# A change to a kernel

A Trainium2 kernel in raw Bass. Each change is traced through the code before it is run; then its result is given, and at the end why.

## The inputs

From the reference program:

~~~python
kernel_name = 'mk_vit_tower_postln_d1_tok_img256_r4_00addf'
~~~

The reference program's inputs, by name, type and shape:

~~~text
x: float32 [4, 64, 128, 64]
L0_tok_W: float32 [64, 1152]
L0_attn_Wq: float32 [64, 64]
L0_attn_bq: float32 [64]
L0_attn_Wk: float32 [64, 64]
L0_attn_bk: float32 [64]
L0_attn_Wv: float32 [64, 64]
L0_attn_bv: float32 [64]
L0_attn_Wo: float32 [64, 64]
L0_attn_bo: float32 [64]
L0_ffn_sW1: float32 [64, 64]
L0_ffn_sb1: float32 [64]
L0_ffn_sW2: float32 [64, 128]
L0_ffn_sb2: float32 [128]
L0_ffn_sW3: float32 [128, 64]
L0_ffn_sb3: float32 [64]
L0_ffn_eW1: float32 [4, 64, 128]
L0_ffn_eb1: float32 [4, 128]
L0_ffn_eW2: float32 [4, 128, 64]
L0_ffn_eb2: float32 [4, 64]
L0_ffn_eW3: float32 [4, 64, 64]
L0_ffn_eb3: float32 [4, 64]
L0_ffn_gW: float32 [64, 4]
L0_ffn_gb: float32 [4]
~~~

## The kernel

This version passes the check below. Parts that the changes do not touch are left out, as marked.

~~~python
from contextlib import ExitStack
import concourse.bass as bass
from concourse import mybir
F32 = mybir.dt.float32
BF16 = mybir.dt.bfloat16
ALU = mybir.AluOpType
ACT = mybir.ActivationFunctionType
AX = mybir.AxisListType
B, C, T, V = 4, 64, 128, 64
PATCH, STRIDE, NPATCH = 16, 8, 16
RF = PATCH + 2
CG = 4
N = V * NPATCH
D, H, DH = 64, 4, 16
NT = N // 128
HALF = N // 2
E = 4
SCALE = float(DH) ** -0.5
CLIP = 10000.0
EPS = 1e-5
TERMS_Q = (0, 1, 2, 0, 1, 0)
TERMS_K = (2, 1, 0, 1, 0, 0)
RUNS = ((0, 3), (3, 5), (5, 6))
KS = 16 * len(TERMS_Q)
KM = KS + 3
KW = 96
# ... lines 27 to 32 left out
    PACK[_name] = (_rows, _at, _cols)
    _at += _cols
PACK_COLS = _at
TOKEN_COLS = PACK["wqk"][1]
STAGES = H * NT
T23_AT, TURN_OUTPUT_AT, OUTPUT_AT, R1T_AT, VAR1_AT, NORM1_AT, H1T_AT = 3, 4, 5, 6, 7, 8, 9
TOKENS_AT = {7: (0, 4), 8: (4, 8)}
CLIP_AT, QK_AT, LOGITS_AT, V_AT = 9, 10, 11, 12
SHARE_AT, RANK_AT, CHOOSE_AT, GATES_AT = 12, 13, 14, 15
WEIGH_AT = {19: 0, 25: 1}
LAST_AT, R2T_AT, T01_AT, VAR2_AT, NORM2_AT = 26, 27, 28, 29, 30
FFN_STEPS = [("s1", 0), ("s1", 1)] + [(k, ch) for ch in range(2) for k in ("e0", "e1", "e2", "e3", "s2", "p0", "p1")]
STEP_STAGES = (10, 10, 11, 12, 13, 14, 15, 16, 17, 18, 19, 20, 21, 22, 23, 24)
FFN_AT = {_s: [k for k, at in zip(FFN_STEPS, STEP_STAGES) if at == _s] for _s in range(STAGES)}
assert FFN_AT[LOGITS_AT]
AHEAD1 = 8
def _head_tiles(who, h):
    return [(who, "sm", h, m, c) for m in range(NT) for c in range(2)]
_n0, _n1 = _head_tiles("n", 0), _head_tiles("n", 1)[:AHEAD1]
NEXT_MAX = _n0[2:] + _n1[:2] + [("n", "t", 0)] + _n1[2:]
# ... lines 53 to 56 left out
FIRST_MAX = _n0[:2] + NEXT_MAX
COUNTS = (3, 3, 2, 2, 2, 2, 2, 2, 2, 2, 2, 2, 2, 2, 2, 2, 2, 2, 2, 2, 2, 2, 3, 2, 3, 2, 2, 2, 2, 2, 2, 2)
BESIDE = {}
for _s in range(STAGES):
    BESIDE[_s], _line = _line[:COUNTS[_s]], _line[COUNTS[_s]:]
assert not _line
SM_SEQ, R_SEQ = [], []
for _s in range(STAGES):
    SM_SEQ += BESIDE[_s] + ([("n", "qk", 0), ("n", "qk", 1)] if _s == QK_AT else [])
    R_SEQ += [("a", "st", _s, c) for c in range(2)] + [("p", *k) for k in FFN_AT.get(_s, ())]
    R_SEQ += [("p", "l3")] if _s == LAST_AT else []
_of_stage = (("p", "t23", T23_AT), ("p", "aot", TURN_OUTPUT_AT), ("p", "wo", OUTPUT_AT), ("p", "r1t", R1T_AT),
             ("p", "h1t", H1T_AT), ("p", "gt", GATES_AT), ("p", "r2t", R2T_AT), ("p", "gl", LOGITS_AT),
             ("n", "tok", min(TOKENS_AT)), ("n", "v", V_AT), ("a", "t01", T01_AT))
M_SEQ = [e[:2] for e in sorted(_of_stage, key=lambda e: e[2])]
PROLOGUE = {"sm": [("n", "qk", 0), ("n", "qk", 1)] + FIRST_MAX, "r": [], "m": [("n", "tok"), ("n", "v")]}
SEQ = {"sm": SM_SEQ, "r": R_SEQ, "m": M_SEQ}
assert len(SM_SEQ) % 2 == 0 and len(R_SEQ) % 3 == 0
class Turn:
    def __init__(self, p, a, n, kind):
        self.p, self.a, self.n, self.kind = p, a, n, kind
        have = [k for k, v in (("p", p), ("a", a), ("n", n)) if v is not None]
        self.seq = PROLOGUE if kind == "prologue" else {r: [e for e in q if e[0] in have] for r, q in SEQ.items()}
        self.start = {}
        for r, q in SEQ.items():
# ... lines 82 to 85 left out
            self.start[r] = {"prologue": 0, "first": first, "loop": second, "last": last, "epilogue": after}[kind]
    def bank(self, ring, key, banks):
        return (self.start[ring] + self.seq[ring].index(key)) % banks
    def uses(self, ring, key=None):
        n = self.start[ring] + (self.seq[ring].index(key) if key else 0)
        return n + len(SEQ[ring]) * self.p if self.kind == "loop" else n
def run_turns(engine, turn):
    turn(Turn(None, 0, 1, "first"))
    with engine.Fori(0, B - 2) as b:
        turn(Turn(b, b + 1, b + 2, "loop"))
    turn(Turn(B - 2, B - 1, None, "last"))
    turn(Turn(B - 1, None, None, "epilogue"))
PROLOGUE_TURN = Turn(None, None, 0, "prologue")
DVE_STEPS = 32
NPT = 4
def vit_layer(nc, x, pack, out):
    with ExitStack() as ctx:
        def sb(name, shape, dt=F32):
            return ctx.enter_context(nc.sbuf_tensor(name, shape, dt))
        def sem(name):
            return ctx.enter_context(nc.semaphore(name))
        banks = [ctx.enter_context(nc.psum_tensor(f"bank{i}", [128, 512], F32)) for i in range(8)]
        sm_bank, r_bank, ot_bank, m_bank = banks[0:2], banks[2:5], banks[5:7], banks[7]
        m_bf = m_bank[:, :].bitcast(BF16)
        qk_dram = nc.dram_tensor("qk_dram", (2, 3 * DH, H * N), BF16)
        mx_dram = nc.dram_tensor("mx_dram", (H, NT, 3, 128), BF16)
        gate_dram = nc.dram_tensor("gate_dram", (E, N), F32)
        pk = sb("pk", [128, PACK_COLS])
        def w(name, r0=0, r1=None):
            rows, at, cols = PACK[name]
            return pk[r0:rows if r1 is None else r1, at:at + cols]
        ident = w("ident")
        ident_bf = sb("ident_bf", [128, 128], BF16)
        mt = sb("mt", [64, CG * 16 * PATCH])
        wtok = sb("wtok", [128, 8, 64])
        xs = sb("xs", [128, NPATCH + 1, 4 * V])
        raw = sb("raw", [128, N])
        vst = sb("vst", [128, NT, D])
        comb = sb("comb", [128, N])
        hc = sb("hc", [KW, N])
        vv = sb("vv", [128, NT, H, 32])
# ... lines 127 to 135 left out
        osb = sb("osb", [128, H, 256])
# ... lines 137 to 167 left out
        token_packed = sem("token_packed")
        packed, x_in, stack01_in, stack23_in, mrow_out, mrow_in = (
            sem(n) for n in ("packed", "x_in", "stack01_in", "stack23_in", "mrow_out", "mrow_in"))
        parts_out, gate_out, gate_in, y_out = (sem(n) for n in ("parts_out", "gate_out", "gate_in", "y_out"))
        ones_set, ident_set, mt_full, mt_read, wt_full, wt_read, pool_set = (
            sem(n) for n in ("ones_set", "ident_set", "mt_full", "mt_read", "wt_full", "wt_read", "pool_set"))
        sm_full, sm_free, r_full, r_free, m_full = (sem(n) for n in ("sm_full", "sm_free", "r_full", "r_free", "m_full"))
        res_done, p1_done, rest_done, p2_done, p3_done = (
            sem(n) for n in ("res_done", "p1_done", "rest_done", "p2_done", "p3_done"))
        raw_done, hc_done, pv_done, osb_done, ao_done = (
            sem(n) for n in ("raw_done", "hc_done", "pv_done", "osb_done", "ao_done"))
        max_done, mpart_done, comb_done, r1_done = (sem(n) for n in ("max_done", "mpart_done", "comb_done", "r1_done"))
        xc_done, sq_done, var_done, rstd_done, h1_done, h1t_done, y_done = (
            sem(n) for n in ("xc_done", "sq_done", "var_done", "rstd_done", "h1_done", "h1t_done", "y_done"))
        logits_done, val_done, vv_done = (sem(n) for n in ("logits_done", "val_done", "vv_done"))
        gl_done, gd_done, ge_done, gu_done, gw_done, gwt_done, e2g_done = (
            sem(n) for n in ("gl_done", "gd_done", "ge_done", "gu_done", "gw_done", "gwt_done", "e2g_done"))
        dve_step = sem("dve_step")
        block = ctx.enter_context(nc.Block())
        x_v = x.rearrange("b c (n g j) v -> b g c n (j v)", n=NPATCH, g=2, j=4)
        x_last = x[:, :, T - 1, :]
        out_v = out.rearrange("b (v g i) o -> b g v (i o)", v=V, g=2, i=NT)
        @block.sync
        def _(sp):
            def load_x(b):
                for g in range(2):
                    sp.dma_start(xs[64 * g:64 * g + 64, 0:NPATCH, :], x_v[b, g]).then_inc(x_in, 16)
                    for j in range(4):
                        sp.dma_start(xs[64 * g:64 * g + 64, NPATCH, V * j:V * j + V], x_last[b]).then_inc(x_in, 16)
            def parts_to_dram(b, first=False):
                if not first:
                    sp.wait_ge(stack23_in, 96 * b)
                for part, done in enumerate((p1_done, p2_done, p3_done)):
                    sp.wait_ge(done, 2 * b + 2)
                    for side in range(2):
                        place = (2 - part if side else part) * DH
                        sp.dma_start(qk_dram[side, place:place + DH, :].rearrange("d (h n) -> (d h) n", h=H),
                                     parts[64 * side:64 * side + 64, part, :]).then_inc(parts_out, 16)
            def stacks(b, h0):
                sp.wait_ge(parts_out, 96 * (b + 1))
                for side, dst in enumerate((qst, kst)):
                    for t0, t1 in RUNS:
                        r0 = DH * (2 - TERMS_K[t0] if side else TERMS_Q[t0])
                        arrived = stack23_in if h0 else stack01_in
                        sp.dma_start(dst[DH * t0:DH * t1, h0:h0 + 2, :].rearrange("p h n -> p (h n)"),
                                     qk_dram[side, r0:r0 + DH * (t1 - t0), N * h0:N * h0 + 2 * N]).then_inc(arrived, 16)
            def max_rows(b, h):
                sp.wait_ge(mpart_done, H * b + h + 1)
                sp.dma_start(mx_dram[h], mpart[:, h % 2, :, :]).then_inc(mrow_out, 16)
                sp.wait_ge(mrow_out, 16 * (H * b + h + 1))
                sp.dma_start(qst[KS:KM, h, :].rearrange("p (j n) -> p j n", j=NT),
                             mx_dram[h].rearrange("j t n -> t j n")).then_inc(mrow_in, 16)
            def gates(b):
                sp.wait_ge(gwt_done, b + 1)
                sp.dma_start(gate_dram.ap().rearrange("e (i n) -> (e i) n", i=NT), gwt[:, :]).then_inc(gate_out, 16)
                sp.wait_ge(gate_out, 16 * (b + 1))
                for e in range(E):
                    sp.dma_start(wgb[64 * (e % 2):64 * (e % 2) + 64, e // 2, :],
                                 gate_dram[e:e + 1, :].to_broadcast([64, N])).then_inc(gate_in, 16)
                sp.dma_start(h1t[KW:KW + E, :], gate_dram.ap()).then_inc(gate_in, 16)
            def store(b):
                sp.wait_ge(y_done, b + 1)
                for g in range(2):
                    sp.dma_start(out_v[b, g], y[64 * g:64 * g + 64, :, :].rearrange("p i o -> p (i o)")).then_inc(y_out, 16)
            def turn(t):
                p, a, n = t.p, t.a, t.n
                if p is not None and a is not None:
                    sp.wait_ge(r_full, t.uses("r"))
                    stacks(a, 2)
                if n is not None:
                    sp.wait_ge(raw_done, 2 * a + 2)
                    load_x(n)
                if a is not None:
# ... lines 241 to 266 left out
        def _(pool):
            for n, (dst, value) in enumerate((
                    (hc[64:KW, :], 0.0), (h1t[64:KW, :], 0.0), (s1o[64:KW, :, :], 0.0),
                    (hc[64:65, :], 1.0), (h1t[64:65, :], 1.0), (s1o[64:65, :, :], 1.0), (vv[:, :, :, 16:32], 1.0),
                    (kst[KS:KM, :, :], 1.0), (halfpow[:, :], -0.5))):
                if n:
                    pool.wait_ge(pool_set, n)
                pool.memset(dst, value).then_inc(pool_set, 1)
            pool.wait_ge(pool_set, 9)
            pool.memset(zero[:, :], 0.0).then_inc(rstd_done, 1)
            pool.wait_ge(rstd_done, 1)
            def third_parts(b, first=False):
                if not first:
                    pool.wait_ge(res_done, b)
                for c in range(2):
                    s = slice(c * HALF, (c + 1) * HALF)
                    pool.wait_ge(p2_done, 2 * b + c + 1)
                    pool.tensor_tensor(parts[:, 2, s], rest[:, s], parts[:, 1, s], ALU.subtract).then_inc(p3_done, 1)
            def rstd(n):
                pool.wait_ge(var_done, n + 1)
                pool.tensor_tensor(st[:, 4, :], st[:, 3, :], halfpow[:, :], ALU.pow).then_inc(rstd_done, 1)
            def turn(t):
                p, a, n = t.p, t.a, t.n
                if a is not None:
                    if p is not None:
                        pool.wait_ge(rstd_done, 2 * p + 1)
                        pool.wait_ge(pv_done, H * NT * a)
                    pool.wait_ge(val_done, a + 1)
                    kept = vst[:, :, :].rearrange("p i (h d) -> p (i h) d", d=DH)
                    pool.tensor_tensor(vv[:, :, :, 0:DH].rearrange("p i h d -> p (i h) d"), kept,
                                       zero[:, :].unsqueeze(2).to_broadcast([128, NT * H, DH]),
                                       ALU.subtract).then_inc(vv_done, 1)
                    if p is not None:
                        pool.wait_ge(m_full, t.uses("m", ("p", "wo")) + 1)
                    pool.wait_ge(raw_done, 2 * a + 2)
                    pool.wait_ge(vv_done, a + 1)
                    pool.tensor_tensor(comb[64:128, :], raw[64:128, :], zero[64:128, 0:1].to_broadcast([64, N]),
                                       ALU.subtract).then_inc(res_done, 1)
                if p is not None:
                    if a is not None:
                        pool.wait_ge(res_done, a + 1)
                    rstd(2 * p)
                if n is not None:
                    if p is not None:
                        pool.wait_ge(rstd_done, 2 * p + 2)
                    third_parts(n)
                if p is not None:
                    pool.wait_ge(rstd_done, 2 * p + 2)
                    if n is not None:
                        pool.wait_ge(p3_done, 2 * n + 2)
                    rstd(2 * p + 1)
            third_parts(0, first=True)
            run_turns(pool, turn)
        @block.tensor
        def _(pe):
            def sm_slot(t, key):
                pe.wait_ge(sm_free, t.uses("sm", key) + 1)
                return sm_bank[t.bank("sm", key, 2)]
            def r_slot(t, key):
                pe.wait_ge(r_free, t.uses("r", key) + 1)
                return r_bank[t.bank("r", key, 3)]
            m_read = {"t01": (ao_done, 4, 2), "t23": (ao_done, 4, 4), "aot": (comb_done, 2, 2), "wo": (r1_done, 1, 1),
                      "r1t": (xc_done, 2, 1), "h1t": (h1t_done, 2, 2), "gl": (gl_done, 1, 1), "gt": (gwt_done, 1, 1),
                      "r2t": (xc_done, 2, 2), "tok": (raw_done, 2, 2), "v": (val_done, 1, 1)}
            def m_slot(t, key):
                at = t.seq["m"].index(key)
                if at:
                    who, name = t.seq["m"][at - 1]
                    x = {"p": t.p, "a": t.a, "n": t.n}[who]
                elif t.kind == "prologue":
                    return
                elif t.kind == "first":
                    name, x = "v", 0
                else:
                    name, x = "t01", t.p
                done, per, offset = m_read[name]
                pe.wait_ge(done, per * x + offset)
            def setup():
                pe.wait_ge(token_packed, 16)
                for g in range(16):
                    mm = pe.matmul(ot_bank[g // 8][0:64, 64 * (g % 8):64 * (g % 8) + 64],
                                   w("wt")[:, 64 * g:64 * g + 64], w("dft"), start=True, stop=True)
                mm.then_inc(mt_full, 1)
                pe.wait_ge(mt_read, 4)
                for kt in range(8):
                    mm = pe.transpose(m_bank[:, 64 * kt:64 * kt + 64], mt[:, 128 * kt:128 * kt + 128], ident[0:64, 0:64])
                mm.then_inc(wt_full, 1)
                pe.wait_ge(wt_read, 1)
                pe.wait_ge(ident_set, 1)
                pe.wait_ge(pool_set, 9)
            def tokens(t, k0=0, k1=8):
                if k0 == 0:
                    m_slot(t, ("n", "tok"))
                    pe.wait_ge(x_in, 160 * (t.n + 1))
                for kt in range(k0, k1):
                    for nn in range(2):
                        n0 = 8 * nn + kt // 4
                        mm = pe.matmul(m_bank[64 * nn:64 * nn + 64, :], wtok[:, kt, :],
                                       xs[:, n0:n0 + 8, V * (kt % 4):V * (kt % 4) + V],
                                       start=(kt == 0), stop=(kt == 7))
                if k1 == 8:
                    mm.then_inc(m_full, 1)
            def project_qk(t):
                pe.wait_ge(hc_done, 2 * t.n + 2)
                for c in range(2):
                    bank = sm_slot(t, ("n", "qk", c))
                    pe.matmul(bank[:, :], w("wqk"), hc[:, c * HALF:(c + 1) * HALF],
                              start=True, stop=True).then_inc(sm_full, 1)
            def project_v(t):
                m_slot(t, ("n", "v"))
                for i in range(NT):
                    mm = pe.matmul(m_bank[:, D * i:D * i + D], hc[:, 128 * i:128 * i + 128], w("wv"), start=True, stop=True)
                mm.then_inc(m_full, 1)
            def maxima(t, keys):
                for key in keys:
                    if key not in t.seq["sm"]:
                        continue
                    x = t.n if key[0] == "n" else t.a
                    bank = sm_slot(t, key)
                    if key[1] == "t":
                        pe.wait_ge(max_done, H * x + key[2] + 1)
                        pe.transpose(bank[0:NT, 0:128], ngm[:, key[2], :], ident).then_inc(sm_full, 1)
                        continue
                    h, m, c = key[2:]
                    if (h, m, c) == (0, 0, 0):
                        pe.wait_ge(stack01_in, 96 * (x + 1))
                    if (h, m, c) == (2, 0, 0):
                        pe.wait_ge(stack23_in, 96 * (x + 1))
                    pe.matmul(bank[:, :], qst[0:KS, h, 128 * m:128 * m + 128], kst[0:KS, h, c * HALF:(c + 1) * HALF],
                              start=True, stop=True).then_inc(sm_full, 1)
            def scores(t, s):
                h, m = s // NT, s % NT
                if m == 0:
                    pe.wait_ge(mrow_in, 16 * (H * t.a + h + 1))
                for c in range(2):
                    bank = r_slot(t, ("a", "st", s, c))
                    pe.matmul(bank[:, :], kst[0:KM, h, 128 * m:128 * m + 128], qst[0:KM, h, c * HALF:(c + 1) * HALF],
                              start=True, stop=True).then_inc(r_full, 1)
            def weigh(t, b, h, m):
                if b is t.p:
                    pe.wait_ge(r_free, t.uses("r") - 2 * (NT - 1 - m) + 3)
                else:
                    pe.wait_ge(r_free, t.uses("r", ("a", "st", NT * h + m, 1)) + 4)
                if m == 0:
                    if t.p is not None or h >= 2:
                        pe.wait_ge(osb_done, H * b + h - 1)
                    if h == 0:
                        pe.wait_ge(vv_done, b + 1)
                for j in range(4):
                    mm = pe.matmul(ot_bank[h % 2][32 * j:32 * j + 32, 0:256], vv[:, m, h, :],
                                   pt[:, m % NPT, 256 * j:256 * j + 256], start=(m == 0), stop=(m == NT - 1),
                                   tile_position=(0, 32 * j))
                mm.then_inc(pv_done, 1)
            def turn_heads(t, who, pair):
                b = t.p if who == "p" else t.a
                m_slot(t, (who, ("t01", "t23")[pair]))
                pe.wait_ge(osb_done, H * b + 2 * pair + 2)
                for n in range(4):
                    mm = pe.transpose(m_bank[:, 128 * n:128 * n + 128],
                                      osb[:, 2 * pair + n // 2, 128 * (n % 2):128 * (n % 2) + 128], ident)
                mm.then_inc(m_full, 1)
            def turn_output(t):
                m_slot(t, ("p", "aot"))
                pe.wait_ge(ao_done, 4 * t.p + 4)
                for i in range(NT // 2):
                    mm = pe.transpose(m_bf[:, 128 * i:128 * i + 128],
                                      ao[:, 2 * i:2 * i + 2, :].rearrange("p a o -> p (a o)"), ident_bf[:, :])
                mm.then_inc(m_full, 1)
            def output(t):
                m_slot(t, ("p", "wo"))
                pe.wait_ge(res_done, t.p + 1)
                for c in range(2):
                    mm = pe.matmul(m_bank[64 * c:64 * c + 64, :], w("wo"), comb[:, c * HALF:(c + 1) * HALF],
                                   start=True, stop=True)
                mm.then_inc(m_full, 1)
            def turn_residual(t, name, src):
                m_slot(t, ("p", name))
                if name == "r1t":
                    pe.wait_ge(r1_done, t.p + 1)
                else:
                    pe.wait_ge(r_free, t.uses("r", ("p", "l3")) + 4)
                for c in range(4):
                    mm = pe.transpose(m_bank[:, 128 * c:128 * c + 128], src[:, 128 * c:128 * c + 128], ident)
                mm.then_inc(m_full, 1)
            def turn_h1(t):
                m_slot(t, ("p", "h1t"))
                pe.wait_ge(h1_done, t.p + 1)
                for c in range(4):
                    mm = pe.transpose(m_bank[:, 128 * c:128 * c + 128],
                                      h1[:, 2 * c:2 * c + 2, :].rearrange("p a o -> p (a o)"), ident)
                mm.then_inc(m_full, 1)
            def turn_logits(t):
                for i in range(NT):
                    mm = pe.transpose(m_bank[:, E * i:E * i + E], logits[:, 128 * i:128 * i + 128], ident[0:E, 0:E])
                mm.then_inc(m_full, 1)
            def turn_gates(t):
                m_slot(t, ("p", "gt"))
                pe.wait_ge(gw_done, t.p + 1)
                pe.transpose(m_bank[0:E * NT, 0:128], gw[:, :, :].rearrange("p e i -> p (e i)"), ident).then_inc(m_full, 1)
            def ffn_step(t, kind, ch):
# ... lines 467 to 479 left out
                else:
                    for k in range(2):
                        e = 2 * int(kind[1]) + k
                        mm = pe.matmul(bank[64 * k:64 * k + 64, :], w("e2")[:, 64 * e:64 * e + 64], e1o[:, ch, e, :],
                                       start=True, stop=True)
                mm.then_inc(r_full, 1)
            def last_layer(t):
                bank = r_slot(t, ("p", "l3"))
                pe.wait_ge(gate_in, 80 * (t.p + 1))
                pe.wait_ge(r_free, t.uses("r", ("p", "s2", 1)) + 4)
                for k in range(4):
                    if k == 2:
                        pe.wait_ge(e2g_done, 4 * t.p + 4)
                    for ch in range(2):
                        lhs = (w("w3"), w("s3"), w("e3")[:, 0:64], w("e3")[:, 64:128])[k]
                        rhs = (h1t[:, ch * HALF:(ch + 1) * HALF], s2o[:, ch, :], e2g[:, ch, 0, :], e2g[:, ch, 1, :])[k]
                        mm = pe.matmul(bank[64 * ch:64 * ch + 64, :], lhs, rhs, start=(k == 0), stop=(k == 3))
                mm.then_inc(r_full, 1)
            def of_p(t, s):
                if s == T23_AT:
                    turn_heads(t, "p", 1)
                if s == TURN_OUTPUT_AT:
                    turn_output(t)
                if s == OUTPUT_AT:
                    output(t)
                if s == R1T_AT:
                    turn_residual(t, "r1t", r1)
                if s == H1T_AT:
                    turn_h1(t)
                if s == GATES_AT:
                    turn_gates(t)
                if s == R2T_AT:
                    turn_residual(t, "r2t", r2)
            def turn(t):
                for s in range(STAGES):
# ... lines 515 to 525 left out
                        if s == LOGITS_AT:
                            turn_logits(t)
                        if s == LAST_AT:
                            last_layer(t)
                    maxima(t, BESIDE[s][1:2])
                    if t.n is not None:
                        if s in TOKENS_AT:
                            tokens(t, *TOKENS_AT[s])
                        if s == V_AT:
                            project_v(t)
                    if s % NT == 1 and s > NT:
                        weigh(t, t.a, s // NT - 1, NT - 2) if t.a is not None else None
                        weigh(t, t.a, s // NT - 1, NT - 1) if t.a is not None else None
                    if s == 1 and t.p is not None:
# ... lines 540 to 552 left out
            project_v(PROLOGUE_TURN)
            maxima(PROLOGUE_TURN, FIRST_MAX)
            run_turns(pe, turn)
        @block.scalar
        def _(act):
            def raw_tokens(t):
                act.wait_ge(m_full, t.uses("m", ("n", "tok")) + 1)
                if t.a is not None:
                    act.wait_ge(res_done, t.a + 1)
                    act.wait_ge(hc_done, 2 * t.a + 2)
                for nn in range(2):
                    dst = raw[64:128, :].rearrange("p (i g v) -> p g i v", g=2, v=V)[:, nn]
                    act.activation(dst, m_bank[64 * nn:64 * nn + 64, :].rearrange("p (i v) -> p i v", v=V),
                                   ACT.Copy).then_inc(raw_done, 1)
            def first_parts(t):
                for c in range(2):
                    act.wait_ge(sm_full, t.uses("sm", ("n", "qk", c)) + 1)
                    bank = sm_bank[t.bank("sm", ("n", "qk", c), 2)]
                    act.activation(parts[:, 0, c * HALF:(c + 1) * HALF], bank[:, :], ACT.Copy).then_inc(p1_done, 1)
            def exponentials(t, s):
                for c in range(2):
                    if t.p is not None or s >= NPT:
                        act.wait_ge(pv_done, H * NT * t.a + s - NPT + 1)
                    key = ("a", "st", s, c)
                    act.wait_ge(r_full, t.uses("r", key) + 1)
                    act.activation(pt[:, s % NPT, c * HALF:(c + 1) * HALF], r_bank[t.bank("r", key, 3)][:, :], ACT.Exp,
                                   scale=SCALE).then_inc(r_free, 1)
            def turned_output(t):
                act.wait_ge(m_full, t.uses("m", ("p", "aot")) + 1)
                for k in range(2):
                    act.activation(comb[0:64, :].rearrange("p (i k n) -> p k i n", k=2, n=128)[:, k],
                                   m_bf[64 * k:64 * k + 64, 0:HALF].rearrange("p (i n) -> p i n", n=128),
                                   ACT.Copy).then_inc(comb_done, 1)
            def projected(t):
                act.wait_ge(m_full, t.uses("m", ("p", "wo")) + 1)
                act.activation(r1[:, :], m_bank[:, :], ACT.Identity, bias=w("bo")).then_inc(r1_done, 1)
            def squares(n):
                act.wait_ge(xc_done, n + 1)
                act.activation(sq[:, :, :], xc[:, :, :], ACT.Square).then_inc(sq_done, 1)
            def turned_h1(t):
                act.wait_ge(m_full, t.uses("m", ("p", "h1t")) + 1)
                for g in range(2):
                    act.activation(h1t[0:64, g * HALF:(g + 1) * HALF], m_bank[64 * g:64 * g + 64, :],
                                   ACT.Copy).then_inc(h1t_done, 1)
            def ffn_step(t, kind, ch):
                key = ("p", kind, ch)
                act.wait_ge(r_full, t.uses("r", key) + 1)
                bank = r_bank[t.bank("r", key, 3)]
                if kind == "s1":
                    dst, src, bias = s1o[0:64, ch, :], bank[0:64, :], 0.0
                    act.activation(logits[:, ch * HALF:(ch + 1) * HALF], bank[64:64 + E, :],
                                   ACT.Copy).then_inc(logits_done, 1)
                elif kind[0] == "e":
                    dst, src, bias = e1o[:, ch, int(kind[1]), :], bank[:, :], 0.0
                elif kind == "s2":
                    dst, src, bias = s2o[:, ch, :], bank[:, :], 0.0
                else:
                    k = int(kind[1])
                    dst, src, bias = e2o[:, ch, k, :], bank[:, :], w("eb2")[:, k:k + 1]
                act.activation(dst, src, ACT.Relu, bias=bias).then_inc(r_free, 1)
            def of_p(t, s):
                p = t.p
                for kind, ch in FFN_AT.get(s, ()):
                    ffn_step(t, kind, ch)
                if s == TURN_OUTPUT_AT:
                    turned_output(t)
                if s == OUTPUT_AT:
                    projected(t)
                if s == R1T_AT:
                    squares(2 * p)
                if s == H1T_AT:
                    turned_h1(t)
                if s == LOGITS_AT:
                    act.wait_ge(gd_done, 2 * p + 1)
                    act.activation(ge[:, :, :], gd[:, :, :], ACT.Exp).then_inc(ge_done, 1)
                if s == SHARE_AT:
                    act.wait_ge(gd_done, 2 * p + 2)
                    act.activation(gu[:, :, :], gd[:, :, :], ACT.Exp).then_inc(gu_done, 1)
                if s == GATES_AT:
                    act.wait_ge(m_full, t.uses("m", ("p", "gt")) + 1)
                    act.activation(gwt[:, :], m_bank[0:E * NT, 0:128], ACT.Copy).then_inc(gwt_done, 1)
                if s == LAST_AT:
                    key = ("p", "l3")
                    act.wait_ge(r_full, t.uses("r", key) + 1)
                    act.activation(r2[:, :], r_bank[t.bank("r", key, 3)][:, :], ACT.Copy).then_inc(r_free, 1)
                if s == R2T_AT:
                    squares(2 * p + 1)
            def turn(t):
                for s in range(STAGES):
                    if t.a is not None:
                        exponentials(t, s)
                    if t.p is not None:
                        of_p(t, s)
                    if t.n is not None:
                        if s == max(TOKENS_AT):
                            raw_tokens(t)
                        if s == QK_AT:
                            first_parts(t)
            act.wait_ge(packed, 16)
            raw_tokens(PROLOGUE_TURN)
            first_parts(PROLOGUE_TURN)
            run_turns(act, turn)
        @block.vector
        def _(dve):
            taken = [0, 0, 0]
            def step(ins):
                taken[1] += 1
                ins.then_inc(dve_step, 1)
                dve.wait_ge(dve_step, DVE_STEPS * taken[2] + (taken[0] + taken[1]))
            def setup():
                dve.memset(later[:, :, 0:1], 3.0).then_inc(sm_free, 2)
                dve.memset(later[:, :, 1:2], 2.0).then_inc(r_free, 3)
                dve.memset(later[:, :, 2:3], 1.0).then_inc(y_out, 1)
                step(dve.memset(later[:, :, 3:4], 0.0))
                dve.wait_ge(token_packed, 16)
                dve.tensor_copy(ident_bf[:, :], ident).then_inc(ident_set, 1)
                dve.wait_ge(mt_full, 1)
                for k in range(2):
                    src = ot_bank[k][0:64, :].rearrange("o (c k g j) -> o k j g c", k=2, g=2, j=4)
                    dst = mt[:, :].rearrange("o (k j g c) -> o k j g c", k=2, j=4, g=2)
                    for half in range(2):
                        dve.tensor_copy(dst[:, half, :, :, 32 * k:32 * k + 32], src[:, half]).then_inc(mt_read, 1)
                dve.wait_ge(wt_full, 1)
                dve.tensor_copy(wtok[:, :, :].rearrange("p k o -> p (k o)"), m_bank[:, :]).then_inc(wt_read, 1)
                dve.wait_ge(pool_set, 9)
            def clip(t):
                dve.wait_ge(raw_done, 2 * t.n + 2)
                for c in range(2):
                    s = slice(c * HALF, (c + 1) * HALF)
                    dve.tensor_scalar(hc[0:64, s], raw[64:128, s], CLIP, -CLIP, ALU.min, ALU.max).then_inc(hc_done, 1)
            def rest_of(t, c):
                s = slice(c * HALF, (c + 1) * HALF)
                key = ("n", "qk", c)
                dve.wait_ge(p1_done, 2 * t.n + c + 1)
                dve.tensor_tensor(rest[:, s], sm_bank[t.bank("sm", key, 2)][:, :], parts[:, 0, s],
                                  ALU.subtract).then_inc(sm_free, 1)
                dve.wait_ge(sm_free, t.uses("sm", key) + 3)
                dve.tensor_copy(parts[:, 1, s], rest[:, s]).then_inc(p2_done, 1)
            def values(t):
                dve.wait_ge(m_full, t.uses("m", ("n", "v")) + 1)
                dve.tensor_copy(vst[:, :, :].rearrange("p i d -> p (i d)"), m_bank[:, :]).then_inc(val_done, 1)
            def max_tile(t, key):
                h, m, c = key[2:]
                dve.wait_ge(sm_full, t.uses("sm", key) + 1)
                dve.tensor_reduce(mx2[:, h, m, c:c + 1], sm_bank[t.bank("sm", key, 2)][:, :], AX.X, ALU.max).then_inc(sm_free, 1)
                if (m, c) == (NT - 1, 1):
                    dve.wait_ge(sm_free, t.uses("sm", key) + 3)
                    dve.tensor_reduce(ngm[:, h, :], mx2[:, h, :, :], AX.X, ALU.max, negate=True).then_inc(max_done, 1)
            def split_max(t, key):
                h = key[2]
                bank = sm_bank[t.bank("sm", key, 2)][0:NT, 0:128]
                dve.wait_ge(sm_full, t.uses("sm", key) + 1)
                step(dve.tensor_copy(mpart[:, h % 2, 0, :], bank))
                dve.tensor_tensor(mrest[:, :], bank, mpart[:, h % 2, 0, :], ALU.subtract).then_inc(sm_free, 1)
                dve.wait_ge(sm_free, t.uses("sm", key) + 3)
                step(dve.tensor_copy(mpart[:, h % 2, 1, :], mrest[:, :]))
                dve.tensor_tensor(mpart[:, h % 2, 2, :], mrest[:, :], mpart[:, h % 2, 1, :],
                                  ALU.subtract).then_inc(mpart_done, 1)
            def maxima(t, keys):
                for key in keys:
                    if key in t.seq["sm"]:
                        (split_max if key[1] == "t" else max_tile)(t, key)
            def head_out(b, h):
                dve.wait_ge(pv_done, H * NT * b + NT * (h + 1))
                dve.tensor_copy(osb[:, h, :], ot_bank[h % 2][:, 0:256]).then_inc(osb_done, 1)
            def divide(t, who, p):
                b = t.p if who == "p" else t.a
                dve.wait_ge(m_full, t.uses("m", (who, ("t01", "t23")[p])) + 1)
                turned = m_bank[:, :].rearrange("p (k a j d) -> p k a j d", k=2, a=2, j=4)
                step(dve.reciprocal(rec[:, p, :, :].rearrange("p k n -> p (k n)"),
                                       m_bank[:, :].rearrange("p (n d) -> p n d", d=32)[:, :, DH]))
                for k in range(2):
                    h = 2 * p + k
                    dst = ao[:, :, DH * h:DH * h + DH].rearrange("p (j a) d -> p a j d", a=2)
                    dve.tensor_tensor(dst, turned[:, k, :, :, 0:DH],
                                      rec[:, p, k, :].rearrange("p (a j) -> p a j", a=2).unsqueeze(3)
                                      .to_broadcast([128, 2, 4, DH]), ALU.mult).then_inc(ao_done, 1)
            def spread(v):
                return v.unsqueeze(2).to_broadcast([128, NT, D])
            def centre(t, name):
                dve.wait_ge(m_full, t.uses("m", ("p", name)) + 1)
                r = m_bank[:, :].rearrange("p (g o) -> p g o", o=D)
                step(dve.tensor_reduce(st[:, 0, :], r, AX.X, ALU.add))
                dve.scalar_tensor_tensor(out=xc[:, :, :], in0=spread(st[:, 0, :]), scalar=-1.0 / D, in1=r,
                                         op0=ALU.mult, op1=ALU.add).then_inc(xc_done, 1)
            def variance(n):
                dve.wait_ge(sq_done, n + 1)
                step(dve.tensor_reduce(st[:, 2, :], sq[:, :, :], AX.X, ALU.add))
                dve.tensor_scalar(st[:, 3, :], st[:, 2, :], 1.0 / D, EPS, ALU.mult, ALU.add).then_inc(var_done, 1)
            def first_norm(b):
                dve.wait_ge(rstd_done, 2 * b + 2)
                dve.tensor_tensor(h1[:, :, :], xc[:, :, :], spread(st[:, 4, :]), ALU.mult).then_inc(h1_done, 1)
            def second_norm(b):
                dve.wait_ge(rstd_done, 2 * b + 3)
                dve.wait_ge(y_out, 32 * b + 1)
                dve.tensor_tensor(y[:, :, :].rearrange("p (a c) o -> p c a o", a=2),
                                  xc[:, :, :].rearrange("p (c a) o -> p c a o", a=2),
                                  st[:, 4, :].rearrange("p (c a) -> p c a", a=2).unsqueeze(3)
                                  .to_broadcast([128, 4, 2, D]), ALU.mult).then_inc(y_done, 1)
            def over(v):
                return v.unsqueeze(2).to_broadcast([128, NT, E])
            def less_maximum(t):
                b = t.p
                dve.wait_ge(m_full, t.uses("m", ("p", "gl")) + 1)
                dve.tensor_copy(gl[:, :, :].rearrange("p i e -> p (i e)"), m_bank[:, 0:NT * E]).then_inc(gl_done, 1)
                dve.wait_ge(gl_done, b + 1)
                step(dve.tensor_reduce(gs[:, 0, :], gl[:, :, :], AX.X, ALU.max))
                dve.tensor_tensor(gd[:, :, :], gl[:, :, :], over(gs[:, 0, :]), ALU.subtract).then_inc(gd_done, 1)
            def shares(b):
                dve.wait_ge(ge_done, b + 1)
                step(dve.tensor_reduce(gs[:, 1, :], ge[:, :, :], AX.X, ALU.add))
                step(dve.reciprocal(gs[:, 2, :], gs[:, 1, :]))
                step(dve.tensor_tensor(gp[:, :, :], ge[:, :, :], over(gs[:, 2, :]), ALU.mult))
                step(dve.tensor_reduce(gs[:, 3, :], gp[:, :, :], AX.X, ALU.max))
                dve.tensor_tensor(gd[:, :, :], gp[:, :, :], over(gs[:, 3, :]), ALU.subtract).then_inc(gd_done, 1)
# ... lines 768 to 787 left out
            def weigh_experts(t, ch):
# ... lines 789 to 791 left out
                for k in range(2):
                    dve.wait_ge(r_free, t.uses("r", ("p", f"p{k}", ch)) + 4)
                    dve.tensor_tensor(e2g[:, ch, k, :], e2o[:, ch, k, :], wgb[:, k, ch * HALF:(ch + 1) * HALF],
                                      ALU.mult).then_inc(e2g_done, 1)
            def of_p(t, s):
                p = t.p
                if s == 2:
                    head_out(p, H - 1)
                if s == T23_AT:
                    divide(t, "p", 1)
                if s == R1T_AT:
                    centre(t, "r1t")
                if s == VAR1_AT:
                    variance(2 * p)
                if s == NORM1_AT:
                    first_norm(p)
                if s == LOGITS_AT:
                    less_maximum(t)
                if s == SHARE_AT:
                    shares(p)
                if s == RANK_AT:
                    rank_gates()
                if s == CHOOSE_AT:
                    choose(p)
                if s in WEIGH_AT:
                    weigh_experts(t, WEIGH_AT[s])
                if s == R2T_AT:
                    centre(t, "r2t")
                if s == VAR2_AT:
                    variance(2 * p + 1)
                if s == NORM2_AT:
                    second_norm(p)
            def turn(t):
                taken[:] = taken[0] + taken[1], 0, (t.p if t.kind == "loop" else 0)
                if t.kind == "last":
                    taken[0] += DVE_STEPS * (B - 3)
                for s in range(STAGES):
                    if t.p is not None:
                        of_p(t, s)
                    if t.n is not None and s == CLIP_AT:
                        clip(t)
                    maxima(t, BESIDE[s])
                    if s % NT == 2 and s > NT and t.a is not None:
                        head_out(t.a, s // NT - 1)
                    if t.n is not None:
                        if s == QK_AT:
                            rest_of(t, 0)
                            rest_of(t, 1)
                        if s == V_AT:
                            values(t)
                    if s == T01_AT and t.a is not None:
# ... lines 843 to 854 left out
    def put(name, value, r0=0, c0=0):
        value = np.asarray(value)
        at = PACK[name][1]
        pack[r0:r0 + value.shape[0], at + c0:at + c0 + value.shape[1]] = value
# ... lines 859 to 888 left out
    tok = a["L0_tok_W"].reshape(D, RF, C // CG, CG)
# ... lines 890 to 893 left out
def kernel(**inputs):
# ... lines 895 to 900 left out
    args = [nc.dram_tensor(n, v.shape, mybir.dt.from_np(v.dtype), kind="ExternalInput").ap() for n, v in arrays.items()]
    out = nc.dram_tensor("out", (B, N, D), F32, kind="ExternalOutput").ap()
# ... lines 903 to 906 left out
~~~

## The check

Each version is built for the chip and then run in the instruction-level simulator with its race detector on. The run must end, and the outputs must be finite and agree with the reference within bounds. A version can fail by a data race, a semaphore race, a deadlock, NaN or inf, wrong values, a read of memory that it has not written, or a refusal by the build. The simulator fills memory that was never written with NaN and refuses most reads of bytes that still belong to an earlier tile.

## Change 1, to the kernel above

~~~diff
--- before.py
+++ after.py
@@ -36,7 +36,7 @@
 TOKEN_COLS = PACK["wqk"][1]
 STAGES = H * NT
 T23_AT, TURN_OUTPUT_AT, OUTPUT_AT, R1T_AT, VAR1_AT, NORM1_AT, H1T_AT = 3, 4, 5, 6, 7, 8, 9
-TOKENS_AT = {7: (0, 4), 8: (4, 8)}
+TOKEN_STAGES = (7, 7, 7, 7, 8, 8, 8, 8)
 CLIP_AT, QK_AT, LOGITS_AT, V_AT = 9, 10, 11, 12
 SHARE_AT, RANK_AT, CHOOSE_AT, GATES_AT = 12, 13, 14, 15
 WEIGH_AT = {19: 0, 25: 1}
@@ -67,9 +67,9 @@
     R_SEQ += [("p", "l3")] if _s == LAST_AT else []
 _of_stage = (("p", "t23", T23_AT), ("p", "aot", TURN_OUTPUT_AT), ("p", "wo", OUTPUT_AT), ("p", "r1t", R1T_AT),
              ("p", "h1t", H1T_AT), ("p", "gt", GATES_AT), ("p", "r2t", R2T_AT), ("p", "gl", LOGITS_AT),
-             ("n", "tok", min(TOKENS_AT)), ("n", "v", V_AT), ("a", "t01", T01_AT))
+             ("a", "t01", T01_AT))
 M_SEQ = [e[:2] for e in sorted(_of_stage, key=lambda e: e[2])]
-PROLOGUE = {"sm": [("n", "qk", 0), ("n", "qk", 1)] + FIRST_MAX, "r": [], "m": [("n", "tok"), ("n", "v")]}
+PROLOGUE = {"sm": [("n", "qk", 0), ("n", "qk", 1)] + FIRST_MAX, "r": [], "m": []}
 SEQ = {"sm": SM_SEQ, "r": R_SEQ, "m": M_SEQ}
 assert len(SM_SEQ) % 2 == 0 and len(R_SEQ) % 3 == 0
 class Turn:
@@ -105,7 +105,7 @@
         def sem(name):
             return ctx.enter_context(nc.semaphore(name))
         banks = [ctx.enter_context(nc.psum_tensor(f"bank{i}", [128, 512], F32)) for i in range(8)]
-        sm_bank, r_bank, ot_bank, m_bank = banks[0:2], banks[2:5], banks[5:7], banks[7]
+        sm_bank, r_bank, ot_bank, token_bank, m_bank = banks[0:2], banks[2:5], banks[5], banks[6], banks[7]
         m_bf = m_bank[:, :].bitcast(BF16)
         qk_dram = nc.dram_tensor("qk_dram", (2, 3 * DH, H * N), BF16)
         mx_dram = nc.dram_tensor("mx_dram", (H, NT, 3, 128), BF16)
@@ -179,6 +179,7 @@
         max_done, mpart_done, comb_done, r1_done = (sem(n) for n in ("max_done", "mpart_done", "comb_done", "r1_done"))
         xc_done, sq_done, var_done, rstd_done, h1_done, h1t_done, y_done = (
             sem(n) for n in ("xc_done", "sq_done", "var_done", "rstd_done", "h1_done", "h1t_done", "y_done"))
+        token_full = sem("token_full")
         logits_done, val_done, vv_done = (sem(n) for n in ("logits_done", "val_done", "vv_done"))
         gl_done, gd_done, ge_done, gu_done, gw_done, gwt_done, e2g_done = (
             sem(n) for n in ("gl_done", "gd_done", "ge_done", "gu_done", "gw_done", "gwt_done", "e2g_done"))
@@ -192,8 +193,8 @@
             def load_x(b):
                 for g in range(2):
                     sp.dma_start(xs[64 * g:64 * g + 64, 0:NPATCH, :], x_v[b, g]).then_inc(x_in, 16)
-                    for j in range(4):
-                        sp.dma_start(xs[64 * g:64 * g + 64, NPATCH, V * j:V * j + V], x_last[b]).then_inc(x_in, 16)
+                    sp.dma_start(xs[64 * g:64 * g + 64, NPATCH, :].rearrange("p (j v) -> p j v", j=4),
+                                 x_last[b].unsqueeze(1).to_broadcast([64, 4, V])).then_inc(x_in, 16)
             def parts_to_dram(b, first=False):
                 if not first:
                     sp.wait_ge(stack23_in, 96 * b)
@@ -327,16 +328,14 @@
                 return r_bank[t.bank("r", key, 3)]
             m_read = {"t01": (ao_done, 4, 2), "t23": (ao_done, 4, 4), "aot": (comb_done, 2, 2), "wo": (r1_done, 1, 1),
                       "r1t": (xc_done, 2, 1), "h1t": (h1t_done, 2, 2), "gl": (gl_done, 1, 1), "gt": (gwt_done, 1, 1),
-                      "r2t": (xc_done, 2, 2), "tok": (raw_done, 2, 2), "v": (val_done, 1, 1)}
+                      "r2t": (xc_done, 2, 2)}
             def m_slot(t, key):
                 at = t.seq["m"].index(key)
                 if at:
                     who, name = t.seq["m"][at - 1]
                     x = {"p": t.p, "a": t.a, "n": t.n}[who]
-                elif t.kind == "prologue":
+                elif t.kind == "first":
                     return
-                elif t.kind == "first":
-                    name, x = "v", 0
                 else:
                     name, x = "t01", t.p
                 done, per, offset = m_read[name]
@@ -344,7 +343,7 @@
             def setup():
                 pe.wait_ge(token_packed, 16)
                 for g in range(16):
-                    mm = pe.matmul(ot_bank[g // 8][0:64, 64 * (g % 8):64 * (g % 8) + 64],
+                    mm = pe.matmul((ot_bank, token_bank)[g // 8][0:64, 64 * (g % 8):64 * (g % 8) + 64],
                                    w("wt")[:, 64 * g:64 * g + 64], w("dft"), start=True, stop=True)
                 mm.then_inc(mt_full, 1)
                 pe.wait_ge(mt_read, 4)
@@ -356,16 +355,17 @@
                 pe.wait_ge(pool_set, 9)
             def tokens(t, k0=0, k1=8):
                 if k0 == 0:
-                    m_slot(t, ("n", "tok"))
-                    pe.wait_ge(x_in, 160 * (t.n + 1))
+                    if t.a is not None:
+                        pe.wait_ge(val_done, t.n)
+                    pe.wait_ge(x_in, 64 * (t.n + 1))
                 for kt in range(k0, k1):
                     for nn in range(2):
                         n0 = 8 * nn + kt // 4
-                        mm = pe.matmul(m_bank[64 * nn:64 * nn + 64, :], wtok[:, kt, :],
+                        mm = pe.matmul(token_bank[64 * nn:64 * nn + 64, :], wtok[:, kt, :],
                                        xs[:, n0:n0 + 8, V * (kt % 4):V * (kt % 4) + V],
                                        start=(kt == 0), stop=(kt == 7))
                 if k1 == 8:
-                    mm.then_inc(m_full, 1)
+                    mm.then_inc(token_full, 1)
             def project_qk(t):
                 pe.wait_ge(hc_done, 2 * t.n + 2)
                 for c in range(2):
@@ -373,10 +373,11 @@
                     pe.matmul(bank[:, :], w("wqk"), hc[:, c * HALF:(c + 1) * HALF],
                               start=True, stop=True).then_inc(sm_full, 1)
             def project_v(t):
-                m_slot(t, ("n", "v"))
+                pe.wait_ge(raw_done, 2 * t.n + 2)
                 for i in range(NT):
-                    mm = pe.matmul(m_bank[:, D * i:D * i + D], hc[:, 128 * i:128 * i + 128], w("wv"), start=True, stop=True)
-                mm.then_inc(m_full, 1)
+                    mm = pe.matmul(token_bank[:, D * i:D * i + D], hc[:, 128 * i:128 * i + 128], w("wv"),
+                                   start=True, stop=True)
+                mm.then_inc(token_full, 1)
             def maxima(t, keys):
                 for key in keys:
                     if key not in t.seq["sm"]:
@@ -413,7 +414,7 @@
                     if h == 0:
                         pe.wait_ge(vv_done, b + 1)
                 for j in range(4):
-                    mm = pe.matmul(ot_bank[h % 2][32 * j:32 * j + 32, 0:256], vv[:, m, h, :],
+                    mm = pe.matmul(ot_bank[32 * j:32 * j + 32, 256 * (h % 2):256 * (h % 2) + 256], vv[:, m, h, :],
                                    pt[:, m % NPT, 256 * j:256 * j + 256], start=(m == 0), stop=(m == NT - 1),
                                    tile_position=(0, 32 * j))
                 mm.then_inc(pv_done, 1)
@@ -529,8 +530,8 @@
                             last_layer(t)
                     maxima(t, BESIDE[s][1:2])
                     if t.n is not None:
-                        if s in TOKENS_AT:
-                            tokens(t, *TOKENS_AT[s])
+                        if s in TOKEN_STAGES:
+                            tokens(t, TOKEN_STAGES.index(s), TOKEN_STAGES.index(s) + TOKEN_STAGES.count(s))
                         if s == V_AT:
                             project_v(t)
                     if s % NT == 1 and s > NT:
@@ -556,13 +557,13 @@
         @block.scalar
         def _(act):
             def raw_tokens(t):
-                act.wait_ge(m_full, t.uses("m", ("n", "tok")) + 1)
+                act.wait_ge(token_full, 2 * t.n + 1)
                 if t.a is not None:
                     act.wait_ge(res_done, t.a + 1)
                     act.wait_ge(hc_done, 2 * t.a + 2)
                 for nn in range(2):
                     dst = raw[64:128, :].rearrange("p (i g v) -> p g i v", g=2, v=V)[:, nn]
-                    act.activation(dst, m_bank[64 * nn:64 * nn + 64, :].rearrange("p (i v) -> p i v", v=V),
+                    act.activation(dst, token_bank[64 * nn:64 * nn + 64, :].rearrange("p (i v) -> p i v", v=V),
                                    ACT.Copy).then_inc(raw_done, 1)
             def first_parts(t):
                 for c in range(2):
@@ -644,7 +645,7 @@
                     if t.p is not None:
                         of_p(t, s)
                     if t.n is not None:
-                        if s == max(TOKENS_AT):
+                        if s == TOKEN_STAGES[-1]:
                             raw_tokens(t)
                         if s == QK_AT:
                             first_parts(t)
@@ -668,7 +669,7 @@
                 dve.tensor_copy(ident_bf[:, :], ident).then_inc(ident_set, 1)
                 dve.wait_ge(mt_full, 1)
                 for k in range(2):
-                    src = ot_bank[k][0:64, :].rearrange("o (c k g j) -> o k j g c", k=2, g=2, j=4)
+                    src = (ot_bank, token_bank)[k][0:64, :].rearrange("o (c k g j) -> o k j g c", k=2, g=2, j=4)
                     dst = mt[:, :].rearrange("o (k j g c) -> o k j g c", k=2, j=4, g=2)
                     for half in range(2):
                         dve.tensor_copy(dst[:, half, :, :, 32 * k:32 * k + 32], src[:, half]).then_inc(mt_read, 1)
@@ -689,8 +690,8 @@
                 dve.wait_ge(sm_free, t.uses("sm", key) + 3)
                 dve.tensor_copy(parts[:, 1, s], rest[:, s]).then_inc(p2_done, 1)
             def values(t):
-                dve.wait_ge(m_full, t.uses("m", ("n", "v")) + 1)
-                dve.tensor_copy(vst[:, :, :].rearrange("p i d -> p (i d)"), m_bank[:, :]).then_inc(val_done, 1)
+                dve.wait_ge(token_full, 2 * t.n + 2)
+                dve.tensor_copy(vst[:, :, :].rearrange("p i d -> p (i d)"), token_bank[:, :]).then_inc(val_done, 1)
             def max_tile(t, key):
                 h, m, c = key[2:]
                 dve.wait_ge(sm_full, t.uses("sm", key) + 1)
@@ -714,7 +715,7 @@
                         (split_max if key[1] == "t" else max_tile)(t, key)
             def head_out(b, h):
                 dve.wait_ge(pv_done, H * NT * b + NT * (h + 1))
-                dve.tensor_copy(osb[:, h, :], ot_bank[h % 2][:, 0:256]).then_inc(osb_done, 1)
+                dve.tensor_copy(osb[:, h, :], ot_bank[:, 256 * (h % 2):256 * (h % 2) + 256]).then_inc(osb_done, 1)
             def divide(t, who, p):
                 b = t.p if who == "p" else t.a
                 dve.wait_ge(m_full, t.uses("m", (who, ("t01", "t23")[p])) + 1)
~~~

### Trace

1. The diff in order:
   - `TOKENS_AT` becomes `TOKEN_STAGES`, eight entries over stages 7 and 8.
   - `("n","tok")` and `("n","v")` leave the `m` ring; the prologue's `m` list becomes empty.
   - `ot_bank` becomes the single bank 5, and bank 6 becomes `token_bank`.
   - Semaphore `token_full` is added.
   - `load_x` replaces four small DMAs per side by one broadcast DMA.
   - `m_read` and `m_slot` lose the token and value cases.
   - Setup matmuls write `(ot_bank, token_bank)[g // 8]`, and the DVE copies read the same pair.
   - `tokens` waits on `val_done` and `x_in` at 64, then writes `token_bank`.
   - `project_v` waits on `raw_done`, then writes `token_bank`.
   - `weigh` writes column half `256 * (h % 2)` of bank 5, and `head_out` reads that half.
   - `raw_tokens` and `values` wait on `token_full` at `2n+1` and `2n+2`.

2. Stages. `TOKEN_STAGES.index(7)` is 0 with count 4, so `tokens(t, 0, 4)`; stage 8 gives index 4 and `tokens(t, 4, 8)`. These are the old pairs, and `TOKEN_STAGES[-1]` is 8, the old maximum. Same schedule.

3. `x_in`. Each side now has two DMAs of 16, so a load adds 64. The wait is `64 * (t.n + 1)`: 64, 128, 192, 256 for n = 0..3. Loads do not overlap on the count, since `load_x(n)` first waits `raw_done` at `2a+2`, which follows the earlier tokens. Destination is 64 partitions by 4 by V; source `x_last[b]` is 64 by V, unsqueezed and broadcast to `[64, 4, V]`. The repeated side is the source, and the destination names each element once. The shapes agree.

4. Do the new `token_full` counts match? PE adds one at the end of `tokens` and one at the end of `project_v`. For n = 0 the values are 1 then 2; for n = 1, 3 then 4; for n = 3, 7 then 8. `raw_tokens` waits 1, 3, 5, 7 and `values` waits 2, 4, 6, 8. A single engine increments, so no wait has two possible suppliers.

5. Is `token_bank` protected between engines? `tokens(n)` for n ≥ 1 waits `val_done >= n`, so DVE's copy for n-1 has finished. ACT reads after `token_full` 2n+1, and `project_v` waits `raw_done >= 2n + 2`, both ACT reads. DVE reads after 2n+2. In setup, PE fills bank 6 and DVE reads it with four `mt_read` increments; PE waits 4 before anything later. The first `tokens` needs no `val_done`. Every handover of bank 6 is covered.

6. Does `hc` stay safe with `m_slot` gone from `project_v`? In the loop PE runs `project_qk` at stage 10 before stage 12, and it waits `hc_done`. Clip n+1 follows `raw_done` of n+1, which follows tokens n+1, issued after `project_v(n)` and behind `val_done`. For `vst`, `weigh` at h = 0, m = 0 waits `vv_done >= b+1` on PE before `project_v` of the next image in PE order. Closed.

7. The `m` ring after removal, by stage: t23 (3), aot (4), wo (5), r1t (6), h1t (9), gl (11), gt (15), r2t (27), t01 (28). `h1t` now waits `xc_done 2p+1`, the reader of r1t. `gt` waits `gl_done p+1`. In the first turn only t01 is present and `m_slot` returns; bank 7's last earlier use is setup's `wt` transpose, whose read was awaited by `wt_read >= 1`. In the loop the first entry waits `ao_done 4p+2`, the t01 divide. The start counts for the ring sit partly in lines left out. The shown part of `uses` derives them from the lists, so nothing shown breaks.

8. The attention bank. Before, even heads were in bank 5 and odd heads in bank 6. Now both are in bank 5: even heads in columns 0..255, odd heads in 256..511. `start=(m == 0)` clears written bits over the whole bank. The last matmul of head h-1 precedes head h on PE, so no open accumulation is cut, and the old data stays. The sums are not damaged by the clear.

9. Can PE write bank 5 while DVE reads it? DVE reads head h-1 by `dve.tensor_copy(osb[:, h, :], ot_bank[:, ...])` after `pv_done` reaches its last weigh. PE at head h, m = 0 waits `osb_done, H * b + h - 1`. For b = 1, h = 2 that is 5: heads 0..3 of image 0 and head 0 of image 1. Head 1 of image 1 needs 6 and is not covered. For the first image, h = 1 has no `osb_done` wait at all. For b = 1, h = 0 the value is 3, leaving head 3 of image 0 uncovered. The wait spares the same column half only, which was enough with two banks.

10. Does another chain order it? `weigh` also waits `r_free`, which ACT alone raises after DVE's initial 3, and ACT has no wait on `osb_done`, so it does not directly show `head_out` done. The score ring: DVE does `maxima(t, BESIDE[s])` and then `head_out` at stage `s % NT == 2`, for example stage 10. PE's tiles at stage 11 wait for tiles two places back, which are the stage 10 tiles; those are freed before `head_out`. Only a stage 12 tile waits on a stage 11 tile that DVE consumes after it. Weighs of m = 6 and 7 fall in stage 9. The placement of the m = 0 weigh is in left-out lines. With `NPT = 4` and six weighs before stage `8(h+1)+1`, a lag of three stages puts it at stage 11, inside the unordered window; this placement is inferred.

11. What does that overlap cost? The weigh covers all four 32-row column tiles, so every quadrant of bank 5, while DVE reads all 128 partitions. The Trainium skill's PSUM page says two engines on one bank and quadrant at once collide even at disjoint columns, and that guarding must be by bank and quadrant. The overlap depends on DVE being later than PE, and DVE carries two or three 512-wide maxima per stage before the copy, so it is plausible. If the weigh ends before the copy begins, the two miss each other, though nothing enforces that.

12. Operands elsewhere: `tile_position=(0, 32 * j)` still matches output partition `32j`; 256 fp32 columns at offset 256 end exactly at the 2 KiB bank end. Legal.

13. Weighing: token counts, slots and bank 6 close. The riskiest place is the merged bank 5, where PE's next head and DVE's `head_out` are unordered. A bank conflict is the forecast, with doubt from the hidden stage of the m = 0 weigh.

Verdict before the run: it fails with a data race (chance of passing: 33 in 100).

### Result

The version failed with a data race.

~~~text
PsumBankConflict: PSUM bank conflict (core 0): DVE READ(bank5) and the earlier PE WRITE(bank5) both use PSUM bank 5, partitions 0-31, and nothing orders them: the earlier instruction is PE instruction #170 and engine DVE is only synchronized with PE instructions through #169.
Prior Instruction I-678 :  PE Matmult wait:S[r_free]>=21 out=[dt.float32@bank5_set+256:[[512, 32], [1, 256]]] in=[dt.float32@pt_set:[[4096, 128], [1, 256]], dt.float32@vv_set+32:[[1024, 128], [1, 32]]] start_tensor_calc=True stop_tensor_calc=False tile_size=(128, 32) tile_position=(0, 0) 
Current Instruction I-3702 : DVE TensorCopy wait:S[pv_done]>=8 out=[dt.float32@osb_set:[[1024, 128], [1, 256]]] in=[dt.float32@bank5_set:[[512, 128], [1, 256]]]  update:S[osb_done]++1
~~~

## Trying a fix

Step 9 found it. PE #170, waiting `r_free` >= 21, is head 1's first `weigh` of image 0 (bank 5, columns 256 up); DVE, behind `pv_done` >= 8, copies head 0. `weigh` must await the immediately preceding copy, count `H * b + h`, including head 1 of the first image.

~~~diff
--- before.py
+++ after.py
@@ -410,6 +410,6 @@
                     pe.wait_ge(r_free, t.uses("r", ("a", "st", NT * h + m, 1)) + 4)
                 if m == 0:
-                    if t.p is not None or h >= 2:
-                        pe.wait_ge(osb_done, H * b + h - 1)
+                    if t.p is not None or h >= 1:
+                        pe.wait_ge(osb_done, H * b + h)
                     if h == 0:
                         pe.wait_ge(vv_done, b + 1)
~~~

Before head h starts, `H * b + h` copies are all those of earlier heads, so bank 5 passes strictly between PE and DVE. The new risk is deadlock: `head_out` follows the two `BESIDE` tiles of stages 10, 18 and 26, which PE must issue before the waiting `weigh`. Synchronization through #169 makes that order likely, though its lines are left out. A hidden fault elsewhere is a smaller risk. Chance of passing: 85 in 100.

The patched version passed the check.

The run bears out the patch and the guess that both `BESIDE` tiles precede the waiting `weigh`, which rested on left-out lines; it was not run on a chip. The wait cures the fault. It gives up the overlap of a head's first `weigh` with the previous head's `head_out`, which two banks allowed; the single bank 5 and `token_bank` stay. The printed code shows no other place to mend.

## Why change 1 failed

The Trainium skill's PSUM page gives the rule: TensorE writing while VectorE reads one bank and quadrant collides even at disjoint columns, which raises an error and mostly returns wrong data. A chip is exposed whenever the two overlap (not run). Before the change, `ot_bank[h % 2]` put adjacent heads in separate banks, so a wait for the copy two heads back sufficed.

The trace in hindsight. Step 9 decided it: it names the unguarded head 1 of the first image.

Step 10 is false at "which are the stage 10 tiles; those are freed before `head_out`" for head 0 when a next image exists. `SM_SEQ` appends `qk` 0 and 1 at stage 10, so stage 11's two tiles wait for those, freed by `rest_of`, which follows `head_out`. The window therefore closes earlier than stated.

Its stage 11 placement was a guess on left-out lines. Since a `weigh` after stage 11's tiles would be ordered in the first turn, the unordered write likely comes before them.

Step 5 is false at "DVE reads it with four `mt_read` increments": bank 6 accounts for two, bank 5 for the other two.

No second fault showed in the patched version.

To carry over. When two alternating PSUM buffers are merged into column halves of one bank, recount the wait before each write so that it covers the other engine's previous read of the same bank and quadrants, not merely its previous read of the same columns.
